# A change to a kernel

A Trainium2 kernel in raw Bass. Each change is traced through the code before it is run; then its result is given, and at the end why.

## The inputs

From the reference program:

~~~python
kernel_name = 'mk_macaron_d1_jaxref_r8_90f93d'
~~~

The reference program's inputs, by name, type and shape:

~~~text
L0_attn_input_sequence: float32 [4, 1024, 128]
L0_attn_Wk: float32 [128, 128]
L0_attn_bk: float32 [128]
L0_attn_gk: float32 [128]
L0_attn_betak: float32 [128]
L0_attn_Wq: float32 [128, 128]
L0_attn_bq: float32 [128]
L0_attn_gq: float32 [128]
L0_attn_betaq: float32 [128]
L0_attn_Wv: float32 [128, 128]
L0_attn_bv: float32 [128]
L0_attn_gv: float32 [128]
L0_attn_betav: float32 [128]
L0_ffn_wqkv: float32 [2, 128, 1536]
L0_ffn_q_scale: float32 [2, 64]
L0_ffn_k_scale: float32 [2, 64]
L0_ffn_wo: float32 [2, 512, 128]
L0_ffn_ln_g: float32 [2, 128]
L0_ffn_ln_b: float32 [2, 128]
L0_ffn_w1: float32 [2, 128, 682]
L0_ffn_b1: float32 [2, 682]
L0_ffn_w2: float32 [2, 341, 128]
L0_ffn_b2: float32 [2, 128]
~~~

## The kernel

This version passes the check below. Parts that the changes do not touch are left out, as marked.

~~~python
from contextlib import ExitStack
import numpy as np
import concourse.bass as bass
from concourse import mybir
ALU = mybir.AluOpType
ACT = mybir.ActivationFunctionType
AX = mybir.AxisListType.X
F32 = mybir.dt.float32
BF16 = mybir.dt.bfloat16
P = 128
DIM = 128
HEADS = 8
DH = 64
WIN = 64
INNER = HEADS * DH
HID = DIM * 4 * 2 // 3
DEPTH = 2
SEQS = 4
SLEN = 1024
TILES = SLEN // P
ITERS = DEPTH * SEQS
NT = ITERS * TILES
PAIRS = HEADS // 2
CH = [(0, 128), (128, 128), (256, HID - 256)]
EPS = 1e-5
QK_SCALE = float(DH) ** 0.5
HALF = TILES // 2
LOAD, TH, QKV, TQK, ATT, WO, FFN_IN = 0, 1, 2, 3, 4, 5, 6
BURST = TILES + FFN_IN - 1
LAST = (ITERS - 1) * TILES + BURST
class Tile:
    def __init__(self, it, c, stack):
        self.it, self.c = it, c
        self.i = c % TILES
        self.first = stack * NT
    def count(self, back=0, every=1, unit=1):
        c = self.c - back + self.first
        k = (c // every + 1) * unit
        return k if self.it is None else self.it * (TILES // every * unit) + k
    def loads(self):
        k = self.c // TILES
        layer = (k if self.it is None else self.it + k) // SEQS
        return layer + (self.first // NT * DEPTH + 1)
def need(eng, sem, count):
    if not isinstance(count, int) or count > 0:
        eng.wait_ge(sem, count)
def pipeline(eng, step, stack):
    def tile_of(it, g):
        def f(skew):
            c = g - skew
            if it is None and not 0 <= c < NT:
                return None
            return Tile(it, c, stack)
        return f
    def burst_of(it, g):
        if (g - BURST) % TILES or (it is None and g < BURST):
            return None
        n = (g - BURST) // TILES + stack * ITERS
        return n if it is None else it + n
    for g in range(TILES):
        step(tile_of(None, g), burst_of(None, g))
    with eng.Fori(1, ITERS) as it:
        for j in range(TILES):
            step(tile_of(it, j), burst_of(it, j))
    for g in range(NT, LAST + 1):
        step(tile_of(None, g), burst_of(None, g))
def build(nc, x_in, w_attn, b_attn, kq_gain, v_gain, wqkv, qk_gain, wo_in, ln_gb, w1_in, b1_in, w2_in,
          b2_in, rope_in, mask_in, ident_in, out):
    stream = nc.dram_tensor("stream", [DEPTH + 1, SEQS, SLEN + 1, DIM], F32, kind="Internal").ap()
    mid = nc.dram_tensor("mid", [SEQS, SLEN, DIM], F32, kind="Internal").ap()
    with ExitStack() as ctx:
        def sb(name, shape, dt=F32):
            return ctx.enter_context(nc.sbuf_tensor(name, shape, dt))
        def ps(name, cols):
            return ctx.enter_context(nc.psum_tensor(name, [P, cols], F32))
        def sem(name):
            return ctx.enter_context(nc.semaphore(name))
        def sems(name, n):
            return [sem(f"{name}{k}") for k in range(n)]
        ident = sb("ident", [P, P])
        ident_b = sb("ident_b", [P, P], BF16)
        mask_f = sb("mask_f", [P, 2, P])
        mask_b = sb("mask_b", [P, 2, P], BF16)
# ... lines 84 to 116 left out
        qgain = sb("qgain", [P, 2, HEADS])
        rope_c = sb("rope_c", [P, 2 * INNER])
        rope_s = sb("rope_s", [P, 2 * INNER])
        q_r = sb("q_r", [P, 2, INNER])
        k_a = sb("k_a", [P, INNER])
        k_r = sb("k_r", [P, 2, INNER])
        qT = sb("qT", [P, 2, PAIRS, P])
        kT = sb("kT", [P, 2, PAIRS, 2, P])
        v_own = sb("v_own", [P, 4, INNER])
        v_prev = sb("v_prev", [P, 4, INNER])
        top = sb("top", [P, 2, HEADS])
        shift = sb("shift", [P, 2, HEADS])
        probs = sb("probs", [P, 2, HEADS, P])
        psums = sb("psums", [P, 2, HEADS])
# ... lines 131 to 155 left out
        QK = ps("QK", 1024)
        VB = ps("VB", 512)
        SC = ps("SC", 1024)
        TT = ps("TT", 1024)
        OB = ps("OB", 512)
# ... lines 161 to 175 left out
        s_k = sem("s_k")
        s_v = sem("s_v")
        s_sq = sem("s_sq")
# ... lines 179 to 185 left out
        s_rot = sem("s_rot")
        s_qr = sem("s_qr")
        s_ka = sem("s_ka")
        s_kr = sem("s_kr")
        s_tqk = sem("s_tqk")
        s_qT = sem("s_qT")
        s_kT = sem("s_kT")
        s_s = sem("s_s")
        s_mx = sem("s_mx")
        s_sh = sem("s_sh")
        s_p = sem("s_p")
        s_tp = sem("s_tp")
# ... lines 198 to 200 left out
        s_rsum = sem("s_rsum")
# ... lines 202 to 208 left out
        s_st2 = sem("s_st2")
# ... lines 210 to 219 left out
        s_xn = sem("s_xn")
# ... lines 221 to 249 left out
        def banks(k):
            src = TT if k % 2 == 0 else QK
            return src[:, 0:512], src[:, 512:1024]
        def qk(ap):
            return ap.rearrange("p (t h d) -> p t h d", t=2, d=DH)
        def rows(ap):
            return ap.rearrange("(t p) c -> p t c", p=P)
        def stack_done(eng, stack):
            eng.wait_ge(s_st, (stack + 1) * ITERS * 32 + 16)
# ... lines 259 to 283 left out
            def load_rope(l, i):
                sp.dma_start(rope[:, i], rope_all[:, l, i]).then_inc(s_rope[i], 16)
            def load_ffn(l):
                sp.dma_start(w_1[:], w_1all[:, l]).then_inc(s_ffnw, 16)
                sp.dma_start(b_1[:], b_1all[:, l]).then_inc(s_ffnw, 16)
                sp.dma_start(b_2[:], b_2all[:, l]).then_inc(s_ffnw, 16)
                for c, (at, n) in enumerate(CH):
                    sp.dma_start(w_2[0:n, c, :], w2_in[l, at:at + n, :]).then_inc(s_ffnw, 16)
            def load_qkv(l):
                sp.dma_start(w_qkv[:], wqkv[l]).then_inc(s_qkvw, 16)
            def load_wo(l):
                sp.dma_start(w_o[:], wo_in[l].rearrange("(c p) n -> p c n", p=P)).then_inc(s_wow, 16)
            def loads(t, l, s):
                i, k = t.i, t.i % 4
                base = P * i
                sp.dma_start(x_att[:, i, :], stream[l, s, base + 1:base + 1 + P, :]).then_inc(s_x[i], 16)
                sp.dma_start(h[:, k, 0:64], stream[l, s, base + 1:base + 1 + P, 0:64]).then_inc(s_h[k], 16)
                sp.dma_start(h[:, k, 64:128], stream[l, s, base:base + P, 64:128]).then_inc(s_h[k], 16)
# ... lines 302 to 314 left out
            def store(l, s, n):
                for half in range(2):
                    need(sp, s_xn, n * 2 + (half + 1))
                    a, b = half * HALF, (half + 1) * HALF
                    sp.dma_start(rows(stream[l + 1, s, 1 + a * P:1 + b * P, :]), x_new[:, a:b, :]).then_inc(s_st, 16)
# ... lines 320 to 323 left out
                        def tile(skew):
                            n = j - skew + c
                            return Tile(it, n, k) if it is not None or 0 <= n < NT else None
# ... lines 327 to 339 left out
                def wait_tile(s_, n, unit=1):
                    need(sp, s_, (n + k * NT + 1) * unit)
# ... lines 342 to 350 left out
                def rope_after(i):
                    def do():
                        wait_tile(s_rot, m + i)
                        load_rope(1, i)
                    return do
                iteration(None, m, 0, SEQS - 1, 0, SEQS - 2,
                          [(i + 3, rope_after(i)) for i in range(TILES - 3)])
                def after_qkv():
                    wait_tile(s_v, m + TILES - 1)
                    load_qkv(1)
                def after_wo():
                    wait_tile(s_y, m + TILES - 1)
                    load_wo(1)
# ... lines 364 to 393 left out
        def _(pe):
            mm = nc.tensor.matmul
            def transpose(dst, src):
                return nc.tensor.transpose(dst, src, ident[:])
            pe.wait_ge(s_w, N_CONST)
# ... lines 399 to 402 left out
                        k = (l * 2 + g) * 3 + c
                        last = mm(VB[0:n, k:k + 1], w_1raw[:, l, g * HID + at:g * HID + at + n],
                                  ln_gb_sb[:, 1, l:l + 1], start=True, stop=True)
            last.then_inc(s_b1mm, 1)
            pe.wait_ge(s_b1, 1)
            def step(stack):
                def f(tile, burst):
                    if t := tile(QKV):
                        i, b = t.i, t.i % 2
                        if i == 0:
                            pe.wait_ge(s_qkvw, t.loads() * 16)
                        pe.wait_ge(s_hT, t.count())
                        need(pe, s_rot, t.count(back=1))
                        need(pe, s_sq, t.count(back=1))
                        for m, signal in ((0, s_q), (1, s_k)):
                            mm(QK[:, m * 512:m * 512 + 512], hT[:, b, :], w_qkv[:, m * 512:m * 512 + 512],
                               start=True, stop=True).then_inc(signal, 1)
                        if t2 := tile(FFN_IN + 1):
                            pe.wait_ge(s_h2T, t2.count())
                        mm(VB[:], hT[:, b, :], w_qkv[:, 1024:1536], start=True, stop=True).then_inc(s_v, 1)
                    if t := tile(WO):
                        if t.i == 0:
                            pe.wait_ge(s_wow, t.loads() * 16)
                        pe.wait_ge(s_oT, t.count())
                        for c in range(PAIRS):
                            last = mm(OB[:, 0:DIM], oT[:, c, :], w_o[:, c, :], start=(c == 0), stop=(c == PAIRS - 1))
                        last.then_inc(s_y, 1)
                    if t := tile(ATT):
                        b = t.i % 2
                        pe.wait_ge(s_p, t.count())
                        pe.wait_ge(s_qT, t.count())
                        pe.wait_ge(s_kT, t.count())
                        for hd in range(HEADS):
                            last = transpose(TT[:, hd * P:hd * P + P], probs[:, b, hd, :])
                        last.then_inc(s_tp, 1)
                    if t := tile(TH):
                        pe.wait_ge(s_h[t.i % 4], t.count(every=4, unit=32))
                        need(pe, s_vown, t.count(back=1))
                        need(pe, s_hT, t.count(back=1))
                        transpose(VB[:, 0:P], h[:, t.i % 4, :]).then_inc(s_th, 1)
                    if t := tile(FFN_IN):
                        pe.wait_ge(s_h2n, t.count())
                        if t2 := tile(QKV):
                            pe.wait_ge(s_vown, t2.count())
                        else:
                            pe.wait_ge(s_h2T, t.count(back=1))
                        transpose(VB[:, P:2 * P], h2n[:, t.i % 2, :]).then_inc(s_th2, 1)
                    if t := tile(ATT):
                        b = t.i % 2
                        pe.wait_ge(s_pTv, t.count())
                        pe.wait_ge(s_pTa, t.count())
                        need(pe, s_xm, t.count(back=1))
                        pe.wait_ge(s_vlo[b], t.count(every=2, unit=16))
                        if t.it is not None or t.c > 0:
                            pe.wait_ge(s_vup[1 - b], t.count(back=1, every=2, unit=16))
                        for w, v in ((0, v_prev), (1, v_own)):
                            for hd in range(HEADS):
                                last = mm(OB[64 * w:64 * w + 64, hd * DH:hd * DH + DH],
                                          pT[:, hd, 64 * w:64 * w + 64], v[:, t.i % 4, hd * DH:hd * DH + DH],
                                          start=True, stop=True)
                        last.then_inc(s_o, 1)
                    if t := tile(TQK):
                        b = t.i % 2
                        pe.wait_ge(s_qr, t.count())
                        pe.wait_ge(s_kr, t.count())
                        for m, src in ((0, q_r), (1, k_r)):
                            for c in range(PAIRS):
                                last = transpose(TT[:, m * 512 + c * P:m * 512 + c * P + P], src[:, b, c * P:c * P + P])
                        last.then_inc(s_tqk, 1)
                    if t := tile(ATT):
                        pe.wait_ge(s_on, t.count())
                        for c in range(PAIRS):
                            last = transpose(OB[:, c * P:c * P + P], o_n[:, c * P:c * P + P])
                        last.then_inc(s_to, 1)
                    if t := tile(TQK):
                        i, b = t.i, t.i % 2
                        need(pe, s_p, t.count(back=1))
                        m = 1 if i == 0 else 0
                        for bank in range(2):
                            mm(SC[:, bank * 512:bank * 512 + 512], ident_b[:],
                               mask_b[:, m:m + 1, :].to_broadcast([P, 4, P]), start=True, stop=False,
                               skip_group_check=True)
                        pe.wait_ge(s_qT, t.count())
                        pe.wait_ge(s_kT, t.count())
                        sc = SC[:, :].rearrange("q (c e b k) -> q c e b k", c=PAIRS, e=2, b=2)
                        for c in range(PAIRS):
                            last = mm(sc[:, c, :, 0, :], qT[:, b, c, :], kT[:, b, c, :, 0:64],
                                      start=False, stop=True, skip_group_check=True)
                        for c in range(PAIRS):
                            if i:
                                last = mm(sc[0:64, c, :, 1, :], qT[:, b, c, 0:64], kT[:, 1 - b, c, :, 64:128],
                                          start=False, stop=True, skip_group_check=True)
                        for c in range(PAIRS):
                            last = mm(sc[64:128, c, :, 1, :], qT[:, b, c, 64:128], kT[:, b, c, :, 64:128],
                                      start=False, stop=True, skip_group_check=True)
                        last.then_inc(s_s, 1)
                    if burst is not None:
                        ffn(tile, burst)
                return f
            def ffn(tile, n):
                last_in = tile(FFN_IN)
                pe.wait_ge(s_h2T, last_in.count())
                pe.wait_ge(s_ffnw, last_in.loads() * 96)
                if t := tile(QKV):
                    pe.wait_ge(s_rot, t.count())
                    pe.wait_ge(s_sq, t.count())
                if t := tile(TQK):
                    pe.wait_ge(s_kT, t.count())
                def w1_pair(k):
                    half, c = divmod(k, 3)
                    at, m = CH[c]
                    a, g = banks(k)
                    if k >= 2:
                        pe.wait_ge(s_act2, n * 6 + (k - 1))
                    rhs = h2T[:, half * 512:half * 512 + 512]
                    mm(g[0:m], w_1[:, HID + at:HID + at + m], rhs, start=True, stop=True)
                    mm(a[0:m], w_1[:, at:at + m], rhs, start=True, stop=True).then_inc(s_w1, 1)
                def w2_half(half):
                    dst = VB if half == 0 else OB
                    pe.wait_ge(s_act2, n * 6 + (3 * half + 3))
                    if half == 0:
                        if t := tile(TH):
                            pe.wait_ge(s_hT, t.count())
                    elif t := tile(ATT):
                        pe.wait_ge(s_oT, t.count())
                    for q in range(HALF):
                        for c, (at, m) in enumerate(CH):
                            last = mm(dst[:, q * DIM:q * DIM + DIM], act2[0:m, half, c, q * P:q * P + P],
                                      w_2[0:m, c, :], start=(c == 0), stop=(c == 2))
                    last.then_inc(s_w2, 1)
                for k in range(4):
                    w1_pair(k)
                w2_half(0)
                w1_pair(4)
                w1_pair(5)
                w2_half(1)
                pe.wait_ge(s_xn, n * 2 + 2)
            pipeline(pe, step(0), 0)
            stack_done(pe, 0)
            with pe.Fori(0, SEQS) as s:
                pe.wait_ge(g_y, s * 2 + (SEQS + 1))
                for i in range(TILES):
                    last = transpose(TT[:, i * P:i * P + P], x_new[:, i, :])
                last.then_inc(g_ty, 1)
                pe.wait_ge(g_yT, s + 1)
                for i in range(TILES):
                    if i >= 2:
                        pe.wait_ge(g_z, s * TILES + (i - 1))
                    mm(QK[:, i % 2 * 512:i % 2 * 512 + 384], h2T[:, i * P:i * P + P],
                       w_kqv[:, :, :].rearrange("p a b -> p (a b)"), start=True, stop=True).then_inc(g_pr, 1)
                zn = act2[:].rearrange("p a b c -> p (a b c)").rearrange("p (i m) -> p i m", i=TILES)
                pe.wait_ge(g_zn, s + 1)
# ... lines 555 to 591 left out
        def _(dve):
# ... lines 593 to 615 left out
            last.then_inc(s_b1, 1)
            def stats(src, n, slot0=0):
                for k in range(n):
                    last = v.bn_stats(st_g[:, slot0 + k, :], src(k))
                return last
            def stats_fence(n):
                dve.wait_ge(g_st, n * 2 - 1)
                v.tensor_copy(fence[:], zeros[:, 0:1]).then_inc(g_st, 1)
            def aggregate(n):
                for k in range(n):
                    last = v.bn_aggr(mv_g[:, k, :], st_g[:, k, :])
                return last
            def layer_norm(src, dst, n_st, n_rs):
                stats(lambda k: src[:, k, :], TILES).then_inc(g_st, 1)
                stats_fence(n_st)
                aggregate(TILES).then_inc(g_mv, 1)
                dve.wait_ge(g_rs, n_rs)
                for k in range(TILES):
                    last = v.tensor_scalar(dst[:, k, :], src[:, k, :], mv_g[:, k, 0:1], rs_g[:, k:k + 1],
                                           ALU.subtract, ALU.mult)
                return last
            for s in range(SEQS):
                dve.wait_ge(g_ld, 16 * (s + 1))
                need(dve, g_sto, 16 * s)
                layer_norm(x_att, x_new, s + 1, s + 1).then_inc(g_y, 1)
            def step(tile, burst):
                if t := tile(FFN_IN):
                    b, k = t.i % 2, t.i % 4
                    dve.wait_ge(s_h2[k], t.count(every=4, unit=48))
                    v.bn_stats(st2[:, b, :], h2[:, k, :]).then_inc(s_st2, 1)
                if t := tile(ATT):
                    b = t.i % 2
                    dve.wait_ge(s_s, t.count())
                    v.tensor_reduce(top[:, b, :], SC[:, :].rearrange("q (h k) -> q h k", h=HEADS), AX, ALU.max).then_inc(s_mx, 1)
                    dve.wait_ge(s_mx, t.count())
                    dve.wait_ge(s_qg, t.count())
                    if t2 := tile(FFN_IN):
                        dve.wait_ge(s_st2, t2.count())
                    v.scalar_tensor_tensor(out=shift[:, b, :], in0=top[:, b, :], scalar=-1.0, in1=qgain[:, b, :],
                                           op0=ALU.mult, op1=ALU.mult).then_inc(s_sh, 1)
                if t := tile(FFN_IN):
                    b = t.i % 2
                    if not tile(ATT):
                        dve.wait_ge(s_st2, t.count())
                    v.bn_aggr(mv2[:, b, :], st2[:, b, :]).then_inc(s_mv2, 1)
                if t := tile(QKV):
# ... lines 662 to 665 left out
                    for m, signal in ((0, s_q), (1, s_k)):
# ... lines 667 to 671 left out
                        for half in range(2):
                            a, o = 32 * half, 32 * (1 - half)
                            last = v.tensor_tensor(qk(rope_s[:])[:, m, :, a:a + 32], src[:, :, o:o + 32],
                                                   sin[:, :, a:a + 32].to_broadcast([P, HEADS, 32]), ALU.mult)
                    last.then_inc(s_rot, 1)
                if t := tile(FFN_IN):
                    b, k = t.i % 2, t.i % 4
                    dve.wait_ge(s_rs2, t.count())
                    need(dve, s_th2, t.count(back=2))
                    v.tensor_scalar(h2n[:, b, :], h2[:, k, :], mv2[:, b, 0:1], rstd2[:, b, :],
                                    ALU.subtract, ALU.mult).then_inc(s_h2n, 1)
                if t := tile(WO):
                    i, b = t.i, t.i % 2
                    dve.wait_ge(s_y, t.count())
                    dve.wait_ge(s_x[i], t.count(every=TILES, unit=16))
                    need(dve, s_xb2, t.count(back=2))
                    v.tensor_tensor(x_mid[:, i, :], OB[:, 0:DIM], x_att[:, i, :], ALU.add).then_inc(s_xm, 1)
                if t := tile(ATT):
                    dve.wait_ge(s_tp, t.count())
                    need(dve, s_o, t.count(back=1))
                    v.tensor_copy(pT[:, 0:4, :], TT[:, 0:512].rearrange("k (h q) -> k h q", h=4)).then_inc(s_pTv, 1)
                if t := tile(QKV):
                    b = t.i % 2
                    dve.wait_ge(s_sq, t.count())
                    need(dve, s_rn, t.count(back=2))
                    v.tensor_reduce(norm2[:, b, :], sq[:].rearrange("p (h d) -> p h d", d=DH), AX, ALU.add).then_inc(s_n2, 1)
                    dve.wait_ge(s_n2, t.count())
                    v.tensor_scalar(clip2[:, b, :], norm2[:, b, :], 1e-24, None, ALU.max).then_inc(s_cl, 1)
                if t := tile(ATT):
                    b = t.i % 2
                    v.reciprocal(rsums[:, b, :], psums[:, b, :]).then_inc(s_rsum, 1)
                    dve.wait_ge(s_rsum, t.count())
                    dve.wait_ge(s_o, t.count())
                    need(dve, s_to, t.count(back=1))
                    v.tensor_tensor(o_n[:].rearrange("q (h d) -> q h d", h=HEADS),
                                    OB[:, :].rearrange("q (h d) -> q h d", h=HEADS),
                                    rsums[:, b, :].unsqueeze(2).to_broadcast([P, HEADS, DH]), ALU.mult).then_inc(s_on, 1)
                if burst is not None:
                    n = burst
                    for k in range(6):
# ... lines 712 to 714 left out
                        v.scalar_tensor_tensor(out=act2[0:m, half, c, :], in0=banks(k)[0][0:m], scalar=b_1[0:m, c:c + 1],
                                               in1=gelu[0:m, k % 2, :], op0=ALU.add, op1=ALU.mult).then_inc(s_act2, 1)
                        if k == 3 or k == 5:
                            half = k // 4
                            dve.wait_ge(s_w2, n * 2 + (half + 1))
                            if half == 0:
                                dve.wait_ge(s_xb2, tile(FFN_IN).count())
                                dve.wait_ge(s_st, n * 32 + 16)
                            src = (VB if half == 0 else OB)[:, :].rearrange("p (t c) -> p t c", t=HALF)
                            v.tensor_tensor(x_new[:, half * HALF:half * HALF + HALF, :], src,
                                            x_b2[:, half * HALF:half * HALF + HALF, :], ALU.add).then_inc(s_xn, 1)
            pipeline(dve, step, 0)
            stack_done(dve, 0)
            with dve.Fori(0, SEQS) as s:
# ... lines 729 to 748 left out
                for i in range(TILES + 1):
# ... lines 750 to 755 left out
                    if i:
# ... lines 757 to 761 left out
                        v.tensor_copy((pT2 if b else pT)[:, 0:4, :],
                                      TT[:, 0:512].rearrange("k (h q) -> k h q", h=4)).then_inc(g_pTv, 1)
                        v.reciprocal(rl_g[:, b:b + 1], sm_g[:, b:b + 1]).then_inc(g_rl, 1)
                        dve.wait_ge(g_rl, s * TILES + (k + 1))
# ... lines 766 to 768 left out
                        v.scalar_tensor_tensor(out=x_2[:, k, :], in0=(OB if b else VB)[:, 0:DIM], scalar=rl_g[:, b:b + 1],
                                               in1=sq[:, k * DIM:k * DIM + DIM], op0=ALU.mult, op1=ALU.add).then_inc(g_x2, 1)
                dve.wait_ge(g_x2, s * TILES + TILES)
                layer_norm(x_2, x_new, s * 3 + (SEQS + 3), s * 3 + (SEQS + 3)).then_inc(g_y, 1)
            pipeline(dve, step, 1)
            for s in range(SEQS):
                dve.wait_ge(g_ld, SEQS * 16 + SEQS * 32 + (s + 1) * 32)
                dve.wait_ge(g_sto, (SEQS * 3 + s) * 16)
                v.scalar_tensor_tensor(out=x_new[:].rearrange("p t c -> p (t c)"), in0=x_b2[:].rearrange("p t c -> p (t c)"),
                                       scalar=0.5, in1=x_att[:].rearrange("p t c -> p (t c)"),
                                       op0=ALU.mult, op1=ALU.add).then_inc(g_x2, 1)
        @block.scalar
        def _(act):
            def copy(dst, src):
                return nc.scalar.activation(dst, src, ACT.Copy)
            def step(tile, burst):
                if t := tile(ATT):
                    b = t.i % 2
                    act.wait_ge(s_sh, t.count())
                    need(act, s_tp, t.count(back=2))
                    need(act, s_rsum, t.count(back=2))
                    for hd in range(HEADS):
                        last = nc.scalar.activation(probs[:, b, hd, :], SC[:, hd * P:hd * P + P], ACT.Exp,
                                                    bias=shift[:, b, hd:hd + 1], scale=qgain[:, b, hd:hd + 1],
                                                    accum_out=psums[:, b, hd:hd + 1])
                    last.then_inc(s_p, 1)
                if t := tile(QKV):
                    b = t.i % 2
                    act.wait_ge(s_v, t.count())
                    need(act, s_o, t.count(back=3))
                    if t.it is not None or t.c >= 2:
                        act.wait_ge(s_vlo[b], t.count(back=2, every=2, unit=16))
                        act.wait_ge(s_vup[b], t.count(back=2, every=2, unit=16))
                    copy(v_own[:, t.i % 4, :], VB[:]).then_inc(s_vown, 1)
                    act.wait_ge(s_k, t.count())
                    need(act, s_n2, t.count(back=1))
                    act.wait_ge(s_rot, t.count())
                    nc.scalar.activation(sq[:], QK[:], ACT.Square).then_inc(s_sq, 1)
                if t := tile(ATT):
                    act.wait_ge(s_tp, t.count())
                    need(act, s_o, t.count(back=1))
                    copy(pT[:, 4:8, :], TT[:, 512:1024].rearrange("k (h q) -> k h q", h=4)).then_inc(s_pTa, 1)
                if t := tile(TH):
                    act.wait_ge(s_th, t.count())
                    if t2 := tile(FFN_IN):
                        act.wait_ge(s_th2, t2.count())
                    need(act, s_v, t.count(back=2))
                    copy(hT[:, t.i % 2, :], VB[:, 0:P]).then_inc(s_hT, 1)
                if t := tile(FFN_IN):
                    act.wait_ge(s_th2, t.count())
                    copy(h2T[:, t.i * P:t.i * P + P], VB[:, P:2 * P]).then_inc(s_h2T, 1)
                if t := tile(TQK):
                    b = t.i % 2
                    act.wait_ge(s_tqk, t.count())
                    need(act, s_s, t.count(back=1))
                    copy(qT[:, b], TT[:, 0:512].rearrange("d (c t) -> d c t", c=PAIRS)).then_inc(s_qT, 1)
                    for e in range(2):
                        last = copy(kT[64 * e:64 * e + 64, b, :, e, :],
                                    TT[64 * e:64 * e + 64, 512:1024].rearrange("d (c t) -> d c t", c=PAIRS))
                    last.then_inc(s_kT, 1)
                if t := tile(ATT):
                    act.wait_ge(s_to, t.count())
                    need(act, s_y, t.count(back=1))
                    copy(oT[:], OB[:].rearrange("d (c t) -> d c t", c=PAIRS)).then_inc(s_oT, 1)
                if burst is not None:
                    n = burst
                    for k in range(6):
                        c = k % 3
                        m = CH[c][1]
                        act.wait_ge(s_w1, n * 6 + (k + 1))
                        if k >= 2:
                            act.wait_ge(s_act2, n * 6 + (k - 1))
                        nc.scalar.activation(gelu[0:m, k % 2, :], banks(k)[1][0:m], ACT.Gelu,
                                             bias=b_1[0:m, 3 + c:4 + c]).then_inc(s_gelu, 1)
            act.wait_ge(s_zero, ZEROED)
            pipeline(act, step, 0)
            stack_done(act, 0)
            with act.Fori(0, SEQS) as s:
                act.wait_ge(g_ty, s + 1)
                copy(h2T[:], TT[:]).then_inc(g_yT, 1)
                for m, src, dst in ((0, TT, rope_c), (1, SC, rope_s)):
                    act.wait_ge(g_tk, s * 2 + (m + 1))
                    nc.scalar.activation(dst[:], src[:], ACT.Identity, bias=kq_gb[:, 2 * m + 1:2 * m + 2],
                                         scale=kq_gb[:, 2 * m:2 * m + 1]).then_inc(g_kT, 1)
                for i in range(TILES + 1):
                    if i < TILES:
# ... lines 855 to 861 left out
                    if i:
# ... lines 863 to 867 left out
                        copy((pT2 if b else pT)[:, 4:8, :],
                             TT[:, 512:1024].rearrange("k (h q) -> k h q", h=4)).then_inc(g_pTa, 1)
            pipeline(act, step, 1)
        @block.gpsimd
        def _(pool):
            g = nc.gpsimd
            pool.wait_ge(s_w, N_CONST)
            for l in range(DEPTH):
                last = g.tensor_scalar(w_1all[:, l, :], w_1raw[:, l, :], ln_gb_sb[:, 0, l:l + 1], None, ALU.mult)
            last.then_inc(s_fold, 1)
            pool.wait_ge(s_zero, ZEROED)
            def rstd(n, mv_count, ve_count):
                need(pool, g_mv, mv_count)
                g.tensor_tensor(ve_g[:, 0:n], mv_g[:, 0:n, 1], epsilon[:, 0:n], ALU.add).then_inc(g_ve, 1)
                pool.wait_ge(g_ve, ve_count)
                g.tensor_tensor(rs_g[:, 0:n], ve_g[:, 0:n], mhalf[:, 0:n], ALU.pow).then_inc(g_rs, 1)
            for s in range(SEQS):
                rstd(TILES, s + 1, s + 1)
            def step(tile, burst):
                if t := tile(FFN_IN):
                    i, b = t.i, t.i % 2
                    if i == 0:
                        pool.wait_ge(s_ffnw, t.loads() * 96)
                        k = t.count(back=TILES, every=TILES, unit=2)
                        need(pool, s_xn, k)
                    pool.wait_ge(s_xm, t.count())
                    g.tensor_tensor(x_b2[:, i, :], x_mid[:, i, :], b_2[:], ALU.add).then_inc(s_xb2, 1)
                    need(pool, s_mv2, t.count())
                    g.tensor_tensor(ve2[:, b, :], mv2[:, b, 1:2], epsilon[:, 0:1], ALU.add).then_inc(s_ve2, 1)
                    pool.wait_ge(s_ve2, t.count())
                    g.tensor_tensor(rstd2[:, b, :], ve2[:, b, :], mhalf[:, 0:1], ALU.pow).then_inc(s_rs2, 1)
                if t := tile(QKV):
                    b = t.i % 2
                    pool.wait_ge(s_rot, t.count())
                    need(pool, s_tqk, t.count(back=2))
                    g.tensor_tensor(q_r[:, b, :], rope_c[:, 0:512], rope_s[:, 0:512], ALU.add).then_inc(s_qr, 1)
                    need(pool, s_kr, t.count(back=1))
                    g.tensor_tensor(k_a[:], rope_c[:, 512:1024], rope_s[:, 512:1024], ALU.add).then_inc(s_ka, 1)
                    pool.wait_ge(s_cl, t.count())
                    g.tensor_tensor(rnorm[:, b, :], clip2[:, b, :], mhalf[:, 0:16], ALU.pow).then_inc(s_rn, 1)
                    pool.wait_ge(s_rn, t.count())
                    pool.wait_ge(s_ka, t.count())
                    g.tensor_tensor(k_r[:, b, :].rearrange("p (h d) -> p h d", h=HEADS),
                                    k_a[:].rearrange("p (h d) -> p h d", h=HEADS),
                                    rnorm[:, b, 8:16].unsqueeze(2).to_broadcast([P, HEADS, DH]), ALU.mult).then_inc(s_kr, 1)
                    need(pool, s_p, t.count(back=2))
                    g.tensor_tensor(qgain[:, b, :], rnorm[:, b, 0:8], gain8[:], ALU.mult).then_inc(s_qg, 1)
            pipeline(pool, step, 0)
            stack_done(pool, 0)
            with pool.Fori(0, SEQS) as s:
                rstd(TILES, s * 3 + (SEQS + 1), s * 3 + (SEQS + 1))
                pool.wait_ge(g_y, s * 2 + (SEQS + 1))
                g.tensor_tensor(sq[:], x_mid[:].rearrange("p t c -> p (t c)"), x_new[:].rearrange("p t c -> p (t c)"),
                                ALU.add).then_inc(g_xy, 1)
                rstd(24, s * 3 + (SEQS + 2), s * 3 + (SEQS + 2))
                pool.wait_ge(g_zn, s + 1)
                z = act2[:].rearrange("p a b c -> p (a b c)").rearrange("p (i m) -> p i m", i=TILES)
                vz = z[:, :, 2 * DIM:3 * DIM]
                g.tensor_tensor(x_b2[:], vz, v_gb[:, 0:1, :].to_broadcast([P, TILES, DIM]), ALU.mult).then_inc(g_vg, 1)
                pool.wait_ge(g_vg, s * 2 + 1)
                g.tensor_tensor(v_g[:], x_b2[:], v_gb[:, 1:2, :].to_broadcast([P, TILES, DIM]), ALU.add).then_inc(g_vg, 1)
                rstd(TILES, s * 3 + (SEQS + 3), s * 3 + (SEQS + 3))
            pipeline(pool, step, 1)
ZEROED = 7
N_CONST = 15 * 16
# ... lines 933 to 940 left out
    scale = np.power(base[None, :], power[:, None]).astype(f)
    cos, sin = np.cos(ang), np.sin(ang)
    rope = np.zeros((SLEN, 2, 2, DH), f)
    for m, sc in ((0, scale), (1, f(1.0) / scale)):
# ... lines 945 to 957 left out
    return (np.ascontiguousarray(rope), np.ascontiguousarray(mask), np.eye(P, dtype=f))
def kernel(**inputs):
# ... lines 960 to 962 left out
    A, L = "L0_attn_", "L0_ffn_"
# ... lines 964 to 982 left out
    args = [nc.dram_tensor(k, v.shape, mybir.dt.from_np(v.dtype), kind="ExternalInput").ap() for k, v in arrays.items()]
    out = nc.dram_tensor("out", [SEQS, SLEN, DIM], F32, kind="ExternalOutput").ap()
# ... lines 985 to 988 left out
~~~

## The check

Each version is built for the chip and then run in the instruction-level simulator with its race detector on. The run must end, and the outputs must be finite and agree with the reference within bounds. A version can fail by a data race, a semaphore race, a deadlock, NaN or inf, wrong values, a read of memory that it has not written, or a refusal by the build. The simulator fills memory that was never written with NaN and refuses most reads of bytes that still belong to an earlier tile.

## Change 1, to the kernel above

~~~diff
--- before.py
+++ after.py
@@ -58,12 +58,12 @@
         n = (g - BURST) // TILES + stack * ITERS
         return n if it is None else it + n
     for g in range(TILES):
-        step(tile_of(None, g), burst_of(None, g))
+        step(tile_of(None, g), burst_of(None, g), None)
     with eng.Fori(1, ITERS) as it:
         for j in range(TILES):
-            step(tile_of(it, j), burst_of(it, j))
+            step(tile_of(it, j), burst_of(it, j), burst_of(it, j - 1))
     for g in range(NT, LAST + 1):
-        step(tile_of(None, g), burst_of(None, g))
+        step(tile_of(None, g), burst_of(None, g), burst_of(None, g - 1))
 def build(nc, x_in, w_attn, b_attn, kq_gain, v_gain, wqkv, qk_gain, wo_in, ln_gb, w1_in, b1_in, w2_in,
           b2_in, rope_in, mask_in, ident_in, out):
     stream = nc.dram_tensor("stream", [DEPTH + 1, SEQS, SLEN + 1, DIM], F32, kind="Internal").ap()
@@ -406,35 +406,41 @@
             last.then_inc(s_b1mm, 1)
             pe.wait_ge(s_b1, 1)
             def step(stack):
-                def f(tile, burst):
+                def f(tile, burst, before):
                     if t := tile(QKV):
                         i, b = t.i, t.i % 2
                         if i == 0:
                             pe.wait_ge(s_qkvw, t.loads() * 16)
                         pe.wait_ge(s_hT, t.count())
-                        need(pe, s_rot, t.count(back=1))
-                        need(pe, s_sq, t.count(back=1))
+                        if tile(TQK + 1):
+                            pe.wait_ge(s_kT, t.count(back=2))
+                        else:
+                            need(pe, s_rot, t.count(back=1))
+                            need(pe, s_sq, t.count(back=1))
                         for m, signal in ((0, s_q), (1, s_k)):
                             mm(QK[:, m * 512:m * 512 + 512], hT[:, b, :], w_qkv[:, m * 512:m * 512 + 512],
                                start=True, stop=True).then_inc(signal, 1)
                         if t2 := tile(FFN_IN + 1):
                             pe.wait_ge(s_h2T, t2.count())
+                        if before is not None:
+                            pe.wait_ge(s_xn, before * 2 + 1)
                         mm(VB[:], hT[:, b, :], w_qkv[:, 1024:1536], start=True, stop=True).then_inc(s_v, 1)
                     if t := tile(WO):
                         if t.i == 0:
                             pe.wait_ge(s_wow, t.loads() * 16)
                         pe.wait_ge(s_oT, t.count())
+                        if before is not None:
+                            pe.wait_ge(s_xn, before * 2 + 2)
                         for c in range(PAIRS):
                             last = mm(OB[:, 0:DIM], oT[:, c, :], w_o[:, c, :], start=(c == 0), stop=(c == PAIRS - 1))
                         last.then_inc(s_y, 1)
                     if t := tile(ATT):
                         b = t.i % 2
-                        pe.wait_ge(s_p, t.count())
-                        pe.wait_ge(s_qT, t.count())
-                        pe.wait_ge(s_kT, t.count())
-                        for hd in range(HEADS):
-                            last = transpose(TT[:, hd * P:hd * P + P], probs[:, b, hd, :])
-                        last.then_inc(s_tp, 1)
+                        for half in range(2):
+                            pe.wait_ge(s_p, t.count(unit=2) + (half - 1))
+                            for hd in range(4 * half, 4 * half + 4):
+                                last = transpose(TT[:, hd * P:hd * P + P], probs[:, b, hd, :])
+                            last.then_inc(s_tp, 1)
                     if t := tile(TH):
                         pe.wait_ge(s_h[t.i % 4], t.count(every=4, unit=32))
                         need(pe, s_vown, t.count(back=1))
@@ -447,6 +453,16 @@
                         else:
                             pe.wait_ge(s_h2T, t.count(back=1))
                         transpose(VB[:, P:2 * P], h2n[:, t.i % 2, :]).then_inc(s_th2, 1)
+                    if t := tile(TQK):
+                        b = t.i % 2
+                        pe.wait_ge(s_qr, t.count())
+                        pe.wait_ge(s_kr, t.count())
+                        if t2 := tile(QKV):
+                            pe.wait_ge(s_sq, t2.count())
+                        for m, src in ((0, q_r), (1, k_r)):
+                            for c in range(PAIRS):
+                                last = transpose(QK[:, m * 512 + c * P:m * 512 + c * P + P], src[:, b, c * P:c * P + P])
+                            last.then_inc(s_tqk, 1)
                     if t := tile(ATT):
                         b = t.i % 2
                         pe.wait_ge(s_pTv, t.count())
@@ -462,13 +478,12 @@
                                           start=True, stop=True)
                         last.then_inc(s_o, 1)
                     if t := tile(TQK):
-                        b = t.i % 2
-                        pe.wait_ge(s_qr, t.count())
-                        pe.wait_ge(s_kr, t.count())
-                        for m, src in ((0, q_r), (1, k_r)):
-                            for c in range(PAIRS):
-                                last = transpose(TT[:, m * 512 + c * P:m * 512 + c * P + P], src[:, b, c * P:c * P + P])
-                        last.then_inc(s_tqk, 1)
+                        need(pe, s_p, t.count(back=1, unit=2))
+                        m = 1 if t.i == 0 else 0
+                        for bank in range(2):
+                            mm(SC[:, bank * 512:bank * 512 + 512], ident_b[:],
+                               mask_b[:, m:m + 1, :].to_broadcast([P, 4, P]), start=True, stop=False,
+                               skip_group_check=True)
                     if t := tile(ATT):
                         pe.wait_ge(s_on, t.count())
                         for c in range(PAIRS):
@@ -476,26 +491,21 @@
                         last.then_inc(s_to, 1)
                     if t := tile(TQK):
                         i, b = t.i, t.i % 2
-                        need(pe, s_p, t.count(back=1))
-                        m = 1 if i == 0 else 0
-                        for bank in range(2):
-                            mm(SC[:, bank * 512:bank * 512 + 512], ident_b[:],
-                               mask_b[:, m:m + 1, :].to_broadcast([P, 4, P]), start=True, stop=False,
-                               skip_group_check=True)
-                        pe.wait_ge(s_qT, t.count())
                         pe.wait_ge(s_kT, t.count())
                         sc = SC[:, :].rearrange("q (c e b k) -> q c e b k", c=PAIRS, e=2, b=2)
-                        for c in range(PAIRS):
-                            last = mm(sc[:, c, :, 0, :], qT[:, b, c, :], kT[:, b, c, :, 0:64],
-                                      start=False, stop=True, skip_group_check=True)
-                        for c in range(PAIRS):
-                            if i:
-                                last = mm(sc[0:64, c, :, 1, :], qT[:, b, c, 0:64], kT[:, 1 - b, c, :, 64:128],
+                        for half in range(2):
+                            chunks = (2 * half, 2 * half + 1)
+                            for c in chunks:
+                                last = mm(sc[:, c, :, 0, :], qT[:, b, c, :], kT[:, b, c, :, 0:64],
                                           start=False, stop=True, skip_group_check=True)
-                        for c in range(PAIRS):
-                            last = mm(sc[64:128, c, :, 1, :], qT[:, b, c, 64:128], kT[:, b, c, :, 64:128],
-                                      start=False, stop=True, skip_group_check=True)
-                        last.then_inc(s_s, 1)
+                            for c in chunks:
+                                if i:
+                                    last = mm(sc[0:64, c, :, 1, :], qT[:, b, c, 0:64], kT[:, 1 - b, c, :, 64:128],
+                                              start=False, stop=True, skip_group_check=True)
+                            for c in chunks:
+                                last = mm(sc[64:128, c, :, 1, :], qT[:, b, c, 64:128], kT[:, b, c, :, 64:128],
+                                          start=False, stop=True, skip_group_check=True)
+                            last.then_inc(s_s, 1)
                     if burst is not None:
                         ffn(tile, burst)
                 return f
@@ -503,11 +513,6 @@
                 last_in = tile(FFN_IN)
                 pe.wait_ge(s_h2T, last_in.count())
                 pe.wait_ge(s_ffnw, last_in.loads() * 96)
-                if t := tile(QKV):
-                    pe.wait_ge(s_rot, t.count())
-                    pe.wait_ge(s_sq, t.count())
-                if t := tile(TQK):
-                    pe.wait_ge(s_kT, t.count())
                 def w1_pair(k):
                     half, c = divmod(k, 3)
                     at, m = CH[c]
@@ -536,7 +541,6 @@
                 w1_pair(4)
                 w1_pair(5)
                 w2_half(1)
-                pe.wait_ge(s_xn, n * 2 + 2)
             pipeline(pe, step(0), 0)
             stack_done(pe, 0)
             with pe.Fori(0, SEQS) as s:
@@ -638,21 +642,25 @@
                 dve.wait_ge(g_ld, 16 * (s + 1))
                 need(dve, g_sto, 16 * s)
                 layer_norm(x_att, x_new, s + 1, s + 1).then_inc(g_y, 1)
-            def step(tile, burst):
+            def step(tile, burst, before):
                 if t := tile(FFN_IN):
                     b, k = t.i % 2, t.i % 4
                     dve.wait_ge(s_h2[k], t.count(every=4, unit=48))
                     v.bn_stats(st2[:, b, :], h2[:, k, :]).then_inc(s_st2, 1)
                 if t := tile(ATT):
                     b = t.i % 2
-                    dve.wait_ge(s_s, t.count())
-                    v.tensor_reduce(top[:, b, :], SC[:, :].rearrange("q (h k) -> q h k", h=HEADS), AX, ALU.max).then_inc(s_mx, 1)
-                    dve.wait_ge(s_mx, t.count())
+                    need(dve, s_p, t.count(back=2, unit=2))
                     dve.wait_ge(s_qg, t.count())
-                    if t2 := tile(FFN_IN):
-                        dve.wait_ge(s_st2, t2.count())
-                    v.scalar_tensor_tensor(out=shift[:, b, :], in0=top[:, b, :], scalar=-1.0, in1=qgain[:, b, :],
-                                           op0=ALU.mult, op1=ALU.mult).then_inc(s_sh, 1)
+                    for half in range(2):
+                        hd = slice(4 * half, 4 * half + 4)
+                        dve.wait_ge(s_s, t.count(unit=2) + (half - 1))
+                        v.tensor_reduce(top[:, b, hd], SC[:, half * 512:half * 512 + 512].rearrange(
+                            "q (h k) -> q h k", h=4), AX, ALU.max).then_inc(s_mx, 1)
+                        if t2 := tile(FFN_IN):
+                            dve.wait_ge(s_st2, t2.count())
+                        dve.wait_ge(s_mx, t.count(unit=2) + (half - 1))
+                        v.scalar_tensor_tensor(out=shift[:, b, hd], in0=top[:, b, hd], scalar=-1.0, in1=qgain[:, b, hd],
+                                               op0=ALU.mult, op1=ALU.mult).then_inc(s_sh, 1)
                 if t := tile(FFN_IN):
                     b = t.i % 2
                     if not tile(ATT):
@@ -687,7 +695,7 @@
                     need(dve, s_xb2, t.count(back=2))
                     v.tensor_tensor(x_mid[:, i, :], OB[:, 0:DIM], x_att[:, i, :], ALU.add).then_inc(s_xm, 1)
                 if t := tile(ATT):
-                    dve.wait_ge(s_tp, t.count())
+                    dve.wait_ge(s_tp, t.count(unit=2) - 1)
                     need(dve, s_o, t.count(back=1))
                     v.tensor_copy(pT[:, 0:4, :], TT[:, 0:512].rearrange("k (h q) -> k h q", h=4)).then_inc(s_pTv, 1)
                 if t := tile(QKV):
@@ -781,17 +789,18 @@
         def _(act):
             def copy(dst, src):
                 return nc.scalar.activation(dst, src, ACT.Copy)
-            def step(tile, burst):
+            def step(tile, burst, before):
                 if t := tile(ATT):
                     b = t.i % 2
-                    act.wait_ge(s_sh, t.count())
-                    need(act, s_tp, t.count(back=2))
+                    need(act, s_tp, t.count(back=2, unit=2))
                     need(act, s_rsum, t.count(back=2))
-                    for hd in range(HEADS):
-                        last = nc.scalar.activation(probs[:, b, hd, :], SC[:, hd * P:hd * P + P], ACT.Exp,
-                                                    bias=shift[:, b, hd:hd + 1], scale=qgain[:, b, hd:hd + 1],
-                                                    accum_out=psums[:, b, hd:hd + 1])
-                    last.then_inc(s_p, 1)
+                    for half in range(2):
+                        act.wait_ge(s_sh, t.count(unit=2) + (half - 1))
+                        for hd in range(4 * half, 4 * half + 4):
+                            last = nc.scalar.activation(probs[:, b, hd, :], SC[:, hd * P:hd * P + P], ACT.Exp,
+                                                        bias=shift[:, b, hd:hd + 1], scale=qgain[:, b, hd:hd + 1],
+                                                        accum_out=psums[:, b, hd:hd + 1])
+                        last.then_inc(s_p, 1)
                 if t := tile(QKV):
                     b = t.i % 2
                     act.wait_ge(s_v, t.count())
@@ -800,12 +809,11 @@
                         act.wait_ge(s_vlo[b], t.count(back=2, every=2, unit=16))
                         act.wait_ge(s_vup[b], t.count(back=2, every=2, unit=16))
                     copy(v_own[:, t.i % 4, :], VB[:]).then_inc(s_vown, 1)
-                    act.wait_ge(s_k, t.count())
                     need(act, s_n2, t.count(back=1))
                     act.wait_ge(s_rot, t.count())
                     nc.scalar.activation(sq[:], QK[:], ACT.Square).then_inc(s_sq, 1)
                 if t := tile(ATT):
-                    act.wait_ge(s_tp, t.count())
+                    act.wait_ge(s_tp, t.count(unit=2))
                     need(act, s_o, t.count(back=1))
                     copy(pT[:, 4:8, :], TT[:, 512:1024].rearrange("k (h q) -> k h q", h=4)).then_inc(s_pTa, 1)
                 if t := tile(TH):
@@ -819,12 +827,13 @@
                     copy(h2T[:, t.i * P:t.i * P + P], VB[:, P:2 * P]).then_inc(s_h2T, 1)
                 if t := tile(TQK):
                     b = t.i % 2
-                    act.wait_ge(s_tqk, t.count())
-                    need(act, s_s, t.count(back=1))
-                    copy(qT[:, b], TT[:, 0:512].rearrange("d (c t) -> d c t", c=PAIRS)).then_inc(s_qT, 1)
+                    act.wait_ge(s_tqk, t.count(unit=2) - 1)
+                    need(act, s_s, t.count(back=1, unit=2))
+                    copy(qT[:, b], QK[:, 0:512].rearrange("d (c t) -> d c t", c=PAIRS)).then_inc(s_qT, 1)
+                    act.wait_ge(s_tqk, t.count(unit=2))
                     for e in range(2):
                         last = copy(kT[64 * e:64 * e + 64, b, :, e, :],
-                                    TT[64 * e:64 * e + 64, 512:1024].rearrange("d (c t) -> d c t", c=PAIRS))
+                                    QK[64 * e:64 * e + 64, 512:1024].rearrange("d (c t) -> d c t", c=PAIRS))
                     last.then_inc(s_kT, 1)
                 if t := tile(ATT):
                     act.wait_ge(s_to, t.count())
@@ -883,7 +892,7 @@
                 g.tensor_tensor(rs_g[:, 0:n], ve_g[:, 0:n], mhalf[:, 0:n], ALU.pow).then_inc(g_rs, 1)
             for s in range(SEQS):
                 rstd(TILES, s + 1, s + 1)
-            def step(tile, burst):
+            def step(tile, burst, before):
                 if t := tile(FFN_IN):
                     i, b = t.i, t.i % 2
                     if i == 0:
@@ -899,7 +908,7 @@
                 if t := tile(QKV):
                     b = t.i % 2
                     pool.wait_ge(s_rot, t.count())
-                    need(pool, s_tqk, t.count(back=2))
+                    need(pool, s_tqk, t.count(back=2, unit=2))
                     g.tensor_tensor(q_r[:, b, :], rope_c[:, 0:512], rope_s[:, 0:512], ALU.add).then_inc(s_qr, 1)
                     need(pool, s_kr, t.count(back=1))
                     g.tensor_tensor(k_a[:], rope_c[:, 512:1024], rope_s[:, 512:1024], ALU.add).then_inc(s_ka, 1)
@@ -910,7 +919,7 @@
                     g.tensor_tensor(k_r[:, b, :].rearrange("p (h d) -> p h d", h=HEADS),
                                     k_a[:].rearrange("p (h d) -> p h d", h=HEADS),
                                     rnorm[:, b, 8:16].unsqueeze(2).to_broadcast([P, HEADS, DH]), ALU.mult).then_inc(s_kr, 1)
-                    need(pool, s_p, t.count(back=2))
+                    need(pool, s_p, t.count(back=2, unit=2))
                     g.tensor_tensor(qgain[:, b, :], rnorm[:, b, 0:8], gain8[:], ALU.mult).then_inc(s_qg, 1)
             pipeline(pool, step, 0)
             stack_done(pool, 0)
~~~

### Trace

1. Hunks in order.
 - `pipeline` passes a third argument `before`, the previous step's burst.
 - PE QKV: the QK-free wait becomes `s_kT` back 2, and VB and OB writes gain `s_xn` waits.
 - PE ATT: probs transposes are split in halves, with `s_p` and `s_tp` at two per tile.
 - PE TQK: transposes move from TT to QK, `s_tqk` counts two per tile, and the mask matmuls move ahead of the o_n transposes. Scores are halved, `s_s` counts two, and the `s_qT` wait goes.
 - `ffn` loses its s_rot/s_sq/s_kT waits and the closing `s_xn` wait.
 - DVE: max and shift are halved (`s_mx`, `s_sh` two per tile); pTv waits `s_tp` at `unit=2` minus 1.
 - ACT: exps are halved, the `s_k` wait goes, and qT/kT are read from QK.
 - Pool: `s_tqk` and `s_p` use unit 2.

2. `before`. BURST = 8+6-1 = 13, so bursts fall on g = 13, 21, ...; in the loop that is j = 5, and `before` is set at j = 6. For it = 1, (5-13)//8 = -1, so n = 0 in both cases. At j = 0, (-1-13)%8 = 2, giving None. LAST = NT+5 has a burst and no later step. The old final wait is taken over by `stack_done`, since stores need `s_xn`. At g = 14, VB waits s_xn 1 and OB waits s_xn 2, and both QKV and WO exist there. These two banks are covered.

3. QK across steps. Is QK free when QKV of tile g-2 writes it? TQK of tile g-4 ran in step g-1, and `pe.wait_ge(s_kT, t.count(back=2))` names that tile. At g = 3 there is no g-4, so the else branch waits s_rot and s_sq of tile 0. After a burst, the last QK pair is k = 5, and w2_half(1) waited `s_act2` at n*6+6, after both DVE and gelu reads. That holds.

4. QK within a step. TQK of tile g-3 overwrites q,k of tile g-2. It waits `s_sq` of g-2, and ACT's Square waits `s_rot`, so DVE's rotation reads are behind it too. The dropped `s_k` is implied by s_rot, as far as the printed loop over `s_q`, `s_k` shows; lines 662-671 are partly left out. At g = NT+2 there is no QKV, and the previous QK readers were closed by s_kT in the step before. Burst pair k = 1 also follows the s_kT wait of the score block. No gap.

5. Can the TQK wait on `s_sq` deadlock? ACT reaches Square after exps (s_sh from scores of step g-1) and v_own (s_v, issued earlier by PE). DVE reaches s_rot without needing PE's TQK. Pool's k_r for g-3 needs s_cl from DVE's step g-1. PV, pTv and pTa follow. No cycle in the printed lines.

6. SC halves. The view strides c by 256 columns, so c = 0,1 are columns 0-511 (bank 0, heads 0-3), and c = 2,3 are bank 1. DVE reduces bank 0 after s_s = 2c+1 while PE writes bank 1. ACT exps bank 0 after s_sh 2c+1, when DVE has left it for bank 1. The PSUM page of the Trainium skill forbids two engines on the same bank and quadrant; here the banks differ. The next mask waits `s_p` back 1 with unit 2, both halves. Good.

7. TT. In the pipeline steps only probs transposes and the burst remain. Half 0 fills bank 0, and DVE copies it at s_tp 2c+1 while PE fills bank 1; ACT copies bank 1 at 2c+2. Overwriting by the next tile follows PE's `s_pTv` and `s_pTa` waits. Closed.

8. The weakened DVE wait removes something else: what ordered `v.reciprocal(rsums[:, b, :], psums[:, b, :])` after the exps? Its own `dve.wait_ge(s_o, ...)` comes after it. Before the change, pTv's `s_tp` implied the whole `s_p` of the tile. Now `s_tp` at 2c+1 means only that PE passed `s_p` at 2c+1: heads 0-3. The reciprocal reads all eight columns; columns 4-7 are written by the second half's `accum_out`, signalled by s_p 2c+2.

9. Does another DVE wait cover it? In a middle step, e.g. g = 20, `dve.wait_ge(s_sq, t.count())` for QKV tile 18 stands before the reciprocal for ATT tile 16. ACT issues Square after both exp halves, and the PSUM page states ScalarE's queue is strict FIFO, so s_sq covers psums there.

10. Epilogue, g = NT+2 = 66: tile(QKV) is c = 64, not below NT, so None. tile(ATT) is c = 62. The norm2 block with its s_sq wait is absent. DVE waits left before the reciprocal are: s_h2; s_p for tile 60; s_qg; s_s and s_mx of 62; s_st2; s_rs2 (Pool, on s_xm and s_mv2); s_th2; s_y of 61, issued by PE before the probs transposes; s_x; s_xb2; s_tp = 2*62+1 = 125; s_o of 61. None needs s_p 126. PE's s_tp 125 followed only s_p 125.

11. So at g = 66 (and 67, tile 63) DVE may read psums[:, b, 4:8] while ACT is still writing them. By the cost figures of the ScalarE page, four further activations take over a microsecond, against four PE transposes and one DVE copy of 512 columns, so the overlap is real and not only formal. Stack 1 repeats it. A later `s_o` wait cannot order an earlier instruction.

12. Remaining places. qT without its own wait: kT copies follow it on ACT's FIFO, and s_kT covers it. qT/kT reuse waits s_s back 1, both halves. shift and top reuse wait s_p back 2. Pool's qgain waits full s_p back 2. Pool q_r reuse waits full s_tqk. These close.

13. Weighing: every other moved access has a line that orders it. The psums read in the drain steps of the first stack has none. No earlier hang or bank conflict was found, so the forecast is a data race on psums between ACT's second-half exps and DVE's reciprocal, met at g = NT+2. Stale sums would be a secondary effect.

Verdict before the run: it fails with a data race (chance of passing: 6 in 100).

### Result

The version failed with a data race.

~~~text
RaceCondition: Single-core race (core 0)
READ(psums) without proper synchronization with prior op WRITE(psums) which is Activation instruction #1108, but this READ is only synchronized with Activation instructions through #1107.
Prior Instruction I-7707 : ACT Activation wait:S[s_sh]>=126 out=[dt.float32@probs_set+512:[[2048, 128], [1, 128]], dt.float32@psums_set+4:[[16, 128], [1, 1]]] in=[dt.float32@SC_set+512:[[1024, 128], [1, 128]], dt.float32@shift_set+4:[[16, 128], [1, 1]], dt.float32@qgain_set+4:[[16, 128], [1, 1]], 0] func=ActivationFunctionType.Exp 
Current Instruction I-5773 : DVE Reciprocal out=[dt.float32@rsums_set:[[16, 128], [1, 8]]] in=[dt.float32@psums_set:[[16, 128], [1, 8]]]  update:S[s_rsum]++1
~~~

## Trying a fix

Steps 8 to 11 found this fault: `s_sh` >= 126 and `psums_set+4` name tile 62, head 4, the second-half Exp; DVE's Reciprocal reads all eight columns. A repair needs `s_p` at both halves just before the reciprocal, leaving the early pTv copy intact.

~~~diff
--- before.py
+++ after.py
@@ -708,4 +708,5 @@
                 if t := tile(ATT):
                     b = t.i % 2
+                    dve.wait_ge(s_p, t.count(unit=2))
                     v.reciprocal(rsums[:, b, :], psums[:, b, :]).then_inc(s_rsum, 1)
                     dve.wait_ge(s_rsum, t.count())
~~~

For tile 62 the new wait is `s_p` >= 126, raised by the last second-half Exp, so all eight sums precede the reciprocal, in both stacks. ACT reaches that increment with `s_sh`, already issued by DVE, and waits two tiles back, so no cycle arises. Uncounted `s_p` increments follow counted ones on ACT. The remaining risk is a second fault hidden behind the first, perhaps against a left-out line; the printed bank and buffer reuses appear closed. Chance of passing: 88 in 100.

The patched version passed the check.

The pass confirms that a full `s_p` wait just before the reciprocal removes the reported race and brings no deadlock in the simulator; it was not run on a chip. It cures the fault. Where `tile(QKV)` exists, the `s_sq` wait already gave this order, so the line adds some only at g = 66 and 67 of each stack. The halved exps and the early pTv copy stay, and the printed lines show no other place to mend.

## Why change 1 failed

The deciding rule is the check's: a read must be ordered, by its own semaphore wait or through a chain of waits, after every write on another engine that it depends on. The overview page of the Trainium skill says the same of the engines, which run in parallel and are ordered only by semaphores. Before the change `s_p` came once, after all eight exps, and PE's wait on it carried that order to DVE through `s_tp`. A chip could be harmed too: the reciprocal could take tile 60's old sums for heads 4-7 (not run).

The trace in hindsight. Step 8 decided it: the halved `s_tp` no longer implies the whole `s_p`. Steps 9 and 10 found where the cover by `s_sq` ends, and both hold on recounting from NT = 2*4*8 = 64. Step 11's overlap is an estimate. With two pointer operands each `Exp` costs about 186 + 2*93 + 0.833*128 = 479 ns, so four exceed a microsecond even with overlap; the PE and DVE side was not costed and nothing was run on a chip, so the step's "real" is not shown. Step 4 rested partly on left-out lines for `s_k`. The patched version, which adds only the one wait, agrees with the closings of steps 2 to 7 and 12 in the simulator.

To carry over. When a semaphore that fired once per tile is split into halves and a consumer's wait is relaxed to the first half, list every later read or write, on that consumer's engine or on an engine that waits for it, that relied on the full count, and test each also in the fill and drain steps, where other stages' waits are absent.
